# A change to a kernel

A Trainium2 kernel in raw Bass. Each change is traced through the code before it is run; then its result is given, and at the end why.

## The inputs

From the reference program:

~~~python
kernel_name = 'mk_conv_preact_d2_conv_nchw512_r4_cc65c7'
~~~

The reference program's inputs, by name, type and shape:

~~~text
x: float32 [32, 128, 16, 16]
L0_conv_grid1: float32 [128, 12]
L0_conv_base_w1: float32 [16, 128]
L0_conv_spline_w1: float32 [16, 128, 8]
L0_conv_scaler1: float32 [16, 128]
L0_conv_grid2: float32 [16, 12]
L0_conv_base_w2: float32 [128, 16]
L0_conv_spline_w2: float32 [128, 16, 8]
L0_conv_scaler2: float32 [128, 16]
L1_conv_w_pw1: float32 [256, 128]
L1_conv_w_pw2: float32 [128, 256]
L1_conv_star_scale: float32 [1]
L1_conv_star_bias: float32 [1]
L1_conv_rw_fc1_w: float32 [64, 128, 1, 1]
L1_conv_rw_fc1_b: float32 [64]
L1_conv_rw_conv_w: float32 [64, 64, 1, 1]
L1_conv_rw_conv_b: float32 [64]
L1_conv_rw_fc2_w: float32 [1024, 64, 1, 1]
L1_conv_rw_fc2_b: float32 [1024]
L1_conv_sp_fc1_w: float32 [64, 128, 3, 3]
L1_conv_sp_fc1_b: float32 [64]
L1_conv_sp_fc2_w: float32 [1024, 64, 3, 3]
L1_conv_sp_fc2_b: float32 [1024]
L1_conv_complex_weights: float32 [16, 9, 4, 2]
L1_conv_spatial_weights: float32 [16, 16, 4]
~~~

## The kernel

This version passes the check below. Parts that the changes do not touch are left out, as marked.

~~~python
from contextlib import ExitStack
import numpy as np
import concourse.bass as bass
from concourse import mybir
F32 = mybir.dt.float32
F16 = mybir.dt.float16
BF16 = mybir.dt.bfloat16
I32 = mybir.dt.int32
ALU = mybir.AluOpType
ACT = mybir.ActivationFunctionType
AX = mybir.AxisListType.X
P = 128
NB = 32
C = 128
SIDE = 16
HW = SIDE * SIDE
MED = 2 * C
NF = 4
HID = 64
TAPS = 9
PAD = SIDE + 2
KH = 16
KNOTS = 12
ORDER = 3
NK = KNOTS - 1 - ORDER
GROUP = 4
EPS = 1e-5
FMAX = 3.4028235e38
# ... lines 29 to 32 left out
LEFT_PART = [0, 0, 0, 1, 1, 2]
RIGHT_PART = [0, 1, 2, 0, 1, 0]
X_CHUNKS = 8
HALF = NB // 2
# ... lines 37 to 40 left out
    half = SIDE // 2
# ... lines 42 to 51 left out
    half = SIDE // 2
    fs = half + 1
    ident = np.eye(P)
    group = np.kron(np.eye(P // GROUP), np.full((GROUP, GROUP), 1.0 / GROUP))
# ... lines 56 to 62 left out
        for part, (ky, kx) in enumerate((fa, fb)):
# ... lines 64 to 80 left out
        self.eng, self.sem, self.base, self.n = eng, sem, 0, 0
    def did(self, ins):
        ins.then_inc(self.sem, 1)
        self.n += 1
    def settle(self):
        self.eng.wait_ge(self.sem, self.base + self.n)
    def then(self, ins):
        self.did(ins)
        self.settle()
# ... lines 90 to 94 left out
EARLY = {"ident": P, "group": P, "grid1": KNOTS, "spline1": NK * KH, "base1": KH, "scaler1": KH}
# ... lines 96 to 102 left out
def build(nc, x, early, kan2, later, sym, branch_r, branch_s, out):
    ctx = ExitStack()
    with ctx:
# ... lines 106 to 109 left out
        def sem(name):
            return ctx.enter_context(nc.semaphore(name))
# ... lines 112 to 119 left out
        ident, group = of(early_sb, EARLY, "ident"), of(early_sb, EARLY, "group")
        grid1_sb, grid2_sb = of(early_sb, EARLY, "grid1"), of(kan2_sb, KAN2, "grid2")
        kan1_t = early_sb[:, columns(EARLY, "spline1").start:columns(EARLY, "base1").stop].rearrange("c (k o) -> c k o", o=KH)
        kan2_t = kan2_sb[:, columns(KAN2, "spline2").start:columns(KAN2, "base2").stop].rearrange("c (k o) -> c k o", o=C)
# ... lines 124 to 138 left out
        conv_h, conv_l = (w[:, 0:(TAPS + 1) * HID].rearrange("p (t o) -> p t o", o=HID) for w in (split_h, split_l))
        pw1_h, pw1_l = (w[:, spans[2]] for w in (split_h, split_l))
        maxima = sb("maxima", [P, 3])
        maxima_t = sb("maxima_t", [3, P])
        maxima_d = sb("maxima_d", [3, 3])
        w_max = sb("w_max", [P, 3])
        w_inv = sb("w_inv", [P, 3])
        ones = sb("ones", [3, P])
        ident_b = sb("ident_b", [P, P], BF16)
        coef = sb("coef", [P, 4, NB])
        eps = sb("eps", [P, 1])
# ... lines 150 to 152 left out
        stats = sb("stats", [P, NB, 6])
        mean = sb("mean", [P, NB])
        var = sb("var", [P, NB])
        g_mean = sb("g_mean", [P, NB])
        small = sb("small", [P, 8, NB])
        nan_mask = sb("nan_mask", [P, NB], I32)
        k_inv = sb("k_inv", [P, 2, ORDER, KNOTS - 1])
        k_den = sb("k_den", [P, 2, ORDER, KNOTS - 1])
        k_in = sb("k_in", [P, 3, NB])
        k_dist = sb("k_dist", [P, KNOTS, NB])
        k_ge = sb("k_ge", [P, KNOTS, NB])
        k_rel = sb("k_rel", [P, ORDER, KNOTS - 1, NB])
        k_bas = sb("k_bas", [P, KNOTS - 1, NB])
        k_t = sb("k_t", [P, KNOTS - 1, NB])
        k_u = sb("k_u", [P, KNOTS - 1, NB])
        k_rhs = sb("k_rhs", [P, NK + 1, NB])
        zpads = sb("zpads", [P, 2, 2, IT, PAD, PAD], F16)
        zpad = [zpads[:, u] for u in range(2)]
# ... lines 171 to 188 left out
        rt_cols = sb("rt_cols", [P, NB, 2, P], BF16)
# ... lines 190 to 194 left out
        y_sb = sb("y_sb", [P, 2, C])
        folded = sb("folded", [P, 2, P])
        waves = sb("waves", [P, 2, P])
        bank = [ps(f"bank{n}", [P, 512])[:, :] for n in range(8)]
        mixed_slot = bank[4].rearrange("p (m a s) -> p m a s", m=2, a=2)
        mixed_pixel = bank[3].rearrange("p (m s) -> p m s", m=2)
        in_x = [sem(f"in_x{n}") for n in range(X_CHUNKS)]
        in_early, in_kan2, in_later, in_sym, in_branch = (sem(n) for n in (
            "in_early", "in_kan2", "in_later", "in_sym", "in_branch"))
        zeroed, const_set, kan_w_ready, inv_ready = (sem(n) for n in ("zeroed", "const_set", "kan_w_ready", "inv_ready"))
        dve_step, pool_step = sem("dve_step"), sem("pool_step")
        max_cols, max_rows, max_diag, max_done, max_ready = (sem(n) for n in (
# ... lines 207 to 217 stand in the diff
        r2_kept, win_ready = sem("r2_kept"), sem("win_ready")
        sums_ready, logits_done, copied, turned, soft_in, soft_exp = (sem(n) for n in (
            "sums_ready", "logits_done", "copied", "turned", "soft_in", "soft_exp"))
        rt_ready, rt_dup, rt_done, rt_out = sem("rt_ready"), sem("rt_dup"), sem("rt_done"), sem("rt_out")
        v_done, relu_ready, sq_ready, xp_ready, eo_ready = (sem(n) for n in (
            "v_done", "relu_ready", "sq_ready", "xp_ready", "eo_ready"))
        dft_done, xt_done, w_done, spec_ready, sw_ready = (sem(n) for n in (
            "dft_done", "xt_done", "w_done", "spec_ready", "sw_ready"))
        terms_ready, prod_ready, qt_ready, y_done, y_ready = (sem(n) for n in (
            "terms_ready", "prod_ready", "qt_ready", "y_done", "y_ready"))
        sp_done, sp_added, folded_done, folded_ready, waves_ready, fin_ready, stored = (sem(n) for n in (
            "sp_done", "sp_added", "folded_done", "folded_ready", "waves_ready", "fin_ready", "stored"))
        def one(ap, n):
# ... lines 231 to 236 stand in the diff
            k = NB // X_CHUNKS
            def load(n):
# ... lines 239 to 248 stand in the diff
            out_v = out.rearrange("b c h w -> c b (h w)")
            with sp.Fori(0, NB) as i:
                sp.wait_ge(fin_ready, i + 1)
                sp.dma_start(one(out_v, i), one(x_all, i)).then_inc(stored, 16)
            sp.wait_ge(stored, 16 * NB)
        @block.gpsimd
        def _(pool):
            steps = Steps(pool, pool_step)
            pool.memset(f_cols[:, :, :], 0.0).then_inc(zeroed, 1)
            pool.memset(zpads[:, :, :, :, :, :], 0.0).then_inc(zeroed, 1)
            pool.memset(win_p[:, :, :], 0.0).then_inc(zeroed, 1)
            pool.memset(r2_p[:, :], 0.0).then_inc(zeroed, 1)
            pool.memset(t_im[:, :, :, :], 0.0).then_inc(zeroed, 1)
# ... lines 262 to 268 stand in the diff
            for part in range(3):
                steps.then(pool.tensor_copy(f_part[:, part, :, :], f_res[:, :, :]))
                if part < 2:
                    steps.then(pool.tensor_tensor(f_res[:, :, :], f_res[:, :, :], f_part[:, part, :, :], ALU.subtract))
            pool.wait_ge(zeroed, 1)
            for g in range(GROUPS):
                for branch in range(2):
# ... lines 276 to 292 stand in the diff
                    pool.wait_ge(y_done, i)
                halved = [t[:, :, :, :].rearrange("p m a (o s) -> p m a o s", o=2) for t in (t_re, t_im)]
                pool.tensor_tensor(prod[:, :, :, 0, :], halved[0][:, :, 0], halved[1][:, :, 1], ALU.subtract).then_inc(prod_ready, 1)
                pool.tensor_tensor(prod[:, :, :, 1, :], halved[0][:, :, 1], halved[1][:, :, 0], ALU.add).then_inc(prod_ready, 1)
            def unfold(i):
# ... lines 298 to 300 left out
                pool.tensor_tensor(waves[:, 0, :], folded[:, 0, :], folded[:, 1, :], ALU.add).then_inc(waves_ready, 1)
                pool.tensor_tensor(waves[:, 1, :], folded[:, 0, :], folded[:, 1, :], ALU.subtract).then_inc(waves_ready, 1)
                pool.wait_ge(waves_ready, 2 * i + 2)
                pool.wait_ge(sp_added, i + 1)
                pool.tensor_tensor(one(x_all, i), one(x_all, i), waves[:, :, :].rearrange("p u s -> p (u s)"), ALU.add).then_inc(fin_ready, 1)
# ... lines 306 to 308 left out
            with pool.Fori(2, NB) as i:
                products(i)
                unfold(i - 1)
            unfold(NB - 1)
        @block.scalar
# ... lines 314 to 341 stand in the diff
                    act.wait_ge(rw1_done, it - 1)
                    act.wait_ge(z_kept, 2 * it - 2)
                for k in range(IT):
                    b = it * IT + k
                    act.activation(zpad[u][:, 0, k, 1:SIDE + 1, 1:SIDE + 1],
                                   one(x_all, b).rearrange("p (h w) -> p h w", w=SIDE), ACT.Identity,
                                   bias=one(coef[:, 3, :].unsqueeze(2), b),
                                   scale=one(coef[:, 2, :].unsqueeze(2), b)).then_inc(zh_ready, 1)
            def hidden(it, u):
                act.wait_ge(rw1_done, it + 1)
                if not isinstance(it, int) or it >= 1:
                    act.wait_ge(rwc_done, it)
                act.activation(r1[:, :], bank[2 + u], ACT.Relu, bias=bias_col[:, 1:2], scale=w_max[:, 1:2]).then_inc(r1_ready, 1)
                act.wait_ge(conv_done, it + 1)
                if not isinstance(it, int) or it >= 1:
                    act.wait_ge(win_ready, it)
                    act.wait_ge(r2_kept, it)
                act.activation(s1[:, :, :, :].rearrange("p j h w -> p (j h w)"), bank[u], ACT.Relu,
                               bias=bias_col[:, 0:1], scale=w_max[:, 0:1]).then_inc(s1_ready, 1)
                act.wait_ge(rwc_done, it + 1)
                if not isinstance(it, int) or it >= 1:
                    act.wait_ge(r2_ready, 2 * it)
                for j in range(2):
# ... lines 365 to 379 stand in the diff
                    act.wait_ge(turned, 1)
                act.activation(by_image[:, :, :].rearrange("p s m -> p (s m)"), bank[7 - half], ACT.Identity).then_inc(copied, 1)
            def exponentials(half):
                act.wait_ge(soft_in, half + 1)
                act.activation(logit, logit, ACT.Exp).then_inc(soft_exp, 1)
            def repeated_parts(half):
                for g in range(GROUPS):
                    part = LEFT_PART[g]
                    if g != LEFT_PART.index(part):
                        act.wait_ge(rt_ready, 3 * half + part + 1)
                        act.activation(rt_cols[:, half * HALF:(half + 1) * HALF, :, g * 8:g * 8 + 8].rearrange("p b m c -> p c m b"),
                                       rt_part[part][:, :, :].rearrange("p (c m) b -> p c m b", m=2), ACT.Identity).then_inc(rt_dup, 1)
# ... lines 392 to 415 left out
            def y_copy(i):
                act.wait_ge(y_done, i + 1)
                if not isinstance(i, int) or i >= 1:
                    act.wait_ge(folded_done, i)
                act.activation(y_sb[:, :, :].rearrange("p a d -> p (a d)"), bank[1][:, 0:2 * C], ACT.Identity).then_inc(y_ready, 1)
            def folded_copy(i):
                act.wait_ge(folded_done, i + 1)
# ... lines 423 to 429 stand in the diff
            hidden(6, 0)
            exponentials(0)
            relu_square(0)
            repeated_parts(0)
            hidden(7, 1)
# ... lines 435 to 464 left out
        def _(dve):
# ... lines 466 to 470 left out
            tt(kan1_t[:, 0:NK, :], kan1_t[:, 0:NK, :],
               scaler1_sb.unsqueeze(1).broadcast_to([C, NK, KH]), ALU.mult).then_inc(kan_w_ready, 1)
            dve.tensor_copy(ident_b[:, :], ident).then_inc(const_set, 1)
            def inverses(layer, n, grid):
                for k in range(1, ORDER + 1):
                    steps.did(tt(k_den[0:n, layer, k - 1, 0:KNOTS - k], grid[:, k:KNOTS], grid[:, 0:KNOTS - k], ALU.subtract))
                steps.settle()
                for k in range(1, ORDER + 1):
                    last = dve.reciprocal(k_inv[0:n, layer, k - 1, 0:KNOTS - k], k_den[0:n, layer, k - 1, 0:KNOTS - k])
                    if k < ORDER:
                        steps.did(last)
                last.then_inc(inv_ready, 1)
            inverses(0, C, grid1_sb)
            dve.wait_ge(in_kan2, 16)
            inverses(1, KH, grid2_sb)
            def statistics(n):
# ... lines 487 to 570 stand in the diff
                    steps.did(dve.tensor_scalar(z32[:, k, :], one(x_all, base + k), one(cza.unsqueeze(2), base + k),
                                                one(czb.unsqueeze(2), base + k), ALU.mult, ALU.add))
                steps.settle()
                dve.wait_ge(zh_ready, base + IT)
                inner = zpad[u][:, :, :, 1:SIDE + 1, 1:SIDE + 1]
                z4 = z32[:, :, :].rearrange("p k (h w) -> p k h w", w=SIDE)
                tt(inner[:, 1], z4, inner[:, 0], ALU.subtract).then_inc(zl_ready, 1)
                for k in range(IT):
                    steps.did(dve.tensor_scalar(one(x_all, base + k), one(x_all, base + k), one(ca.unsqueeze(2), base + k),
                                                one(cb.unsqueeze(2), base + k), ALU.mult, ALU.add))
                steps.settle()
                dve.wait_ge(zl_ready, it + 1)
                kept = z_all[:, bass.ds(base, IT), :, :] if not isinstance(base, int) else z_all[:, base:base + IT, :, :]
                for part in range(2):
                    dve.tensor_copy(kept[:, :, part, :].rearrange("p k (h w) -> p k h w", w=SIDE),
                                    inner[:, part]).then_inc(z_kept, 1)
            def windows(it):
                dve.wait_ge(s1_ready, it + 1)
                flat = s1[:, :, :, :].rearrange("p j h w -> p (j h) w")
                mid = rows[:, 1, :, :].rearrange("p j h -> p (j h)")
                steps.then(dve.tensor_reduce(mid, flat, AX, ALU.add))
                steps.did(tt(rows[:, 0, :, :], rows[:, 1, :, :], s1[:, :, :, SIDE - 1], ALU.subtract))
                steps.then(tt(rows[:, 2, :, :], rows[:, 1, :, :], s1[:, :, :, 0], ALU.subtract))
                def at(ky):
                    w = win[:, ky]
                    return w[:, :, it, :] if isinstance(it, int) else w[:, :, bass.ds(it, 1), :].squeeze(2)
                steps.then(dve.tensor_reduce(at(1), rows[:, :, :, :], AX, ALU.add))
                steps.did(tt(at(0), at(1), rows[:, :, :, SIDE - 1], ALU.subtract))
                tt(at(2), at(1), rows[:, :, :, 0], ALU.subtract).then_inc(win_ready, 1)
                dve.wait_ge(win_ready, it + 1)
                steps.settle()
                dve.wait_ge(r2_ready, 2 * it + 2)
# ... lines 603 to 617 stand in the diff
                if half:
                    dve.wait_ge(logits_done, 1)
                its = slice(half * NIT // 2, (half + 1) * NIT // 2)
                dve.wait_ge(r2_kept, its.stop)
                win_b = win_p[:, :, :].rearrange("p q (n g j) -> p q n g j", g=2, j=2)[:, :, its]
                taps = win[:, :, :, :, :].rearrange("p a b n j -> p (a b) n j")[:, :, its]
                r2_b = r2_p[:, :].rearrange("p (n g j) -> p n g j", g=2, j=2)[:, its]
                for g in range(2):
                    rows_g = slice(HID * g, HID * g + HID)
                    for u in range(2):
                        rows_u = slice(HID * u, HID * u + HID)
                        dve.tensor_scalar(win_b[rows_u, 0:4, :, g, :], taps[rows_g, u:8:2], 1.0 / HW, None, ALU.mult).then_inc(sums_ready, 1)
                    dve.tensor_scalar(win_b[HID:P, 4, :, g, :], taps[rows_g, 8], 1.0 / HW, None, ALU.mult).then_inc(sums_ready, 1)
                    dve.tensor_scalar(r2_b[:, :, g, :], r2_sum[rows_g, its, :], 1.0 / HW, None, ALU.mult).then_inc(sums_ready, 1)
# ... lines 632 to 673 left out
            def terms(i):
# ... lines 675 to 679 left out
                tt(t_re[:, :, :, 2:P], spec[:, :, :, 2:P], mixed_slot[:, :, 0, 2:P].unsqueeze(2).broadcast_to(wide_shape), ALU.mult).then_inc(terms_ready, 1)
                tt(t_im[:, :, :, 2:P], spec[:, :, :, 2:P], mixed_slot[:, :, 1, 2:P].unsqueeze(2).broadcast_to(wide_shape), ALU.mult).then_inc(terms_ready, 1)
                tt(t_re[:, :, :, 0:2], spec[:, :, :, 0:2], mixed_slot[:, :, :, 0:2], ALU.mult).then_inc(terms_ready, 1)
            def spatial(i):
                dve.wait_ge(sw_ready, i + 1)
                dve.wait_ge(xt_done, i + 1)
                if not isinstance(i, int) or i >= 1:
                    dve.wait_ge(sp_done, i)
                tt(qt[:, :, :], bank[5].rearrange("p (m s) -> p m s", m=2), swt[:, :, :], ALU.mult).then_inc(qt_ready, 1)
            def finish(i):
# ... lines 690 to 696 stand in the diff
            windows(6)
            routing(0)
            halves(0)
            windows(7)
# ... lines 701 to 725 left out
        def _(pe):
            mm = pe.matmul
            def turn(dst, src, n):
                return pe.transpose(dst, src, ident[0:n, 0:n])
            pe.wait_ge(in_sym, 16)
            for part in range(2):
                for k in range(4):
                    u, c = divmod(k, 2)
# ... lines 734 to 788 stand in the diff
            def logits(half):
                pe.wait_ge(in_branch, 32)
                pe.wait_ge(sums_ready, 8 * (half + 1))
                for p in range(PAIRS):
                    for f in range(NF):
                        mm(bank[7 - half][NB * f:NB * f + NB, 0:MED], win_p[:, p, :], sp_t[:, p, f, :],
                           start=(p == 0), stop=(p == PAIRS - 1))
                for f in range(NF):
                    last = mm(bank[7 - half][NB * f:NB * f + NB, MED:2 * MED], r2_p[:, :], rwf_t[:, f, :], start=True, stop=True)
                last.then_inc(logits_done, 1)
            def turn_logits(half):
                pe.wait_ge(copied, half + 1)
                dst = bank[7 - half][:, 0:16 * HALF].rearrange("p (s f m b) -> p s m f b", s=2, f=NF, m=2)
                pick = ident.rearrange("p (f b) -> p f b", f=NF)[:, :, half * HALF:(half + 1) * HALF]
                for s in range(2):
                    for m in range(2):
                        last = mm(dst[:, s, m], by_image[:, s, m * P:(m + 1) * P], pick, start=True, stop=True)
# ... lines 806 to 808 left out
            def expand(i):
# ... lines 810 to 812 left out
                for t in range(2):
                    cols = slice(t * P, (t + 1) * P)
                    for n, (part, w) in enumerate(((0, pw1_h), (1, pw1_h), (0, pw1_l))):
                        last = mm(bank[0][:, t * MED:(t + 1) * MED], z[:, part, cols], w, start=(n == 0), stop=(n == 2))
                last.then_inc(v_done, 1)
            def transform(i):
# ... lines 819 to 821 left out
                dst = bank[2].rearrange("p (m a s) -> p m a s", m=2, a=2)
                for odd in range(2):
                    for m in range(2):
                        last = mm(dst[:, m, :, 64 * odd:64 * odd + 64], eo[:, odd, m * P:(m + 1) * P], forward[:, odd, :, :],
# ... lines 826 to 829 left out
                for m in range(2):
                    for t in range(2):
                        last = turn(bank[5][:, m * HW + t * P:m * HW + (t + 1) * P], xp[:, t, m * P:(m + 1) * P], P)
                last.then_inc(xt_done, 1)
            def mix(i):
# ... lines 835 to 838 left out
                for m in range(2):
                    for side in range(2):
                        last = mm(bank[4 - side][:, m * HW:(m + 1) * HW], route[:, m, :], filters[:, side * HW:(side + 1) * HW],
                                  start=True, stop=True)
                last.then_inc(w_done, 1)
            def turn_route(i):
# ... lines 845 to 852 left out
                for m in range(2):
                    last = mm(bank[7][:, m * P:(m + 1) * P], cols[:, m, :], ident_b[:, :], start=True, stop=True)
                last.then_inc(rt_done, 1)
            def reduce(i):
# ... lines 857 to 859 left out
                for odd in range(2):
                    for m in range(2):
                        last = mm(bank[1][:, odd * C:(odd + 1) * C], prod[:, m, odd].rearrange("p a s -> p (a s)"), pw2_t[:, m, :],
                                  start=(m == 0), stop=(m == 1))
                last.then_inc(y_done, 1)
            def compose(i, turned_routes):
# ... lines 866 to 868 left out
                for m in range(2):
                    last = mm(bank[6][:, 0:HW], pw2_t[:, m, :], qt[:, m, :], start=(m == 0), stop=(m == 1))
# ... lines 871 to 875 left out
                for odd in range(2):
                    last = mm(bank[7][:, (2 + odd) * P:(3 + odd) * P], y_sb[:, odd, :], inverse[:, odd, :], start=True, stop=True)
# ... lines 878 to 967 left out
~~~

## The check

Each version is built for the chip and then run in the instruction-level simulator with its race detector on. The run must end, and the outputs must be finite and agree with the reference within bounds. A version can fail by a data race, a semaphore race, a deadlock, NaN or inf, wrong values, a read of memory that it has not written, or a refusal by the build. The simulator fills memory that was never written with NaN and refuses most reads of bytes that still belong to an earlier tile.

## Change 1, to the kernel above

~~~diff
--- before.py
+++ after.py
@@ -207,11 +207,11 @@
             "max_cols", "max_rows", "max_diag", "max_done", "max_ready"))
         scaled, split_hi, split_lo = sem("scaled"), sem("split_hi"), sem("split_lo")
         filt_done, filt_copied, filt_cols, filt_ready = (sem(n) for n in ("filt_done", "filt_copied", "filt_cols", "filt_ready"))
-        dist_ready, rel_ready = sem("dist_ready"), sem("rel_ready")
-        gm_in, gm_out = sem("gm_in"), sem("gm_out")
-        var_ready, std_ready = sem("var_ready"), sem("std_ready")
-        kan_in, kan_sig, kan_rhs, kan_done = sem("kan_in"), sem("kan_sig"), sem("kan_rhs"), sem("kan_done")
-        coef_ready = sem("coef_ready")
+        dist_ready, rel_ready, gm_in, gm_out, var_ready, std_ready, kan_in, kan_sig, kan_rhs, kan_done, coef_ready = (
+            [sem(f"{name}{half}") for half in range(2)] for name in (
+                "dist_ready", "rel_ready", "gm_in", "gm_out", "var_ready", "std_ready", "kan_in", "kan_sig",
+                "kan_rhs", "kan_done", "coef_ready"))
+        tables_set = sem("tables_set")
         zh_ready, zl_ready, z_kept = sem("zh_ready"), sem("zl_ready"), sem("z_kept")
         rw1_done, conv_done, rwc_done = sem("rw1_done"), sem("conv_done"), sem("rwc_done")
         r1_ready, s1_ready, r2_ready = sem("r1_ready"), sem("s1_ready"), sem("r2_ready")
@@ -231,6 +231,10 @@
             if isinstance(n, int):
                 return ap[:, n]
             return ap[:, bass.ds(n, 1)].squeeze(1)
+        def half_of(half):
+            return slice(half * HALF, (half + 1) * HALF)
+        kan_bank = [bank[6], bank[7]]
+        gm_var, gm_mean, kan_hid, kan_out = ([b[:, n * HALF:(n + 1) * HALF] for b in kan_bank] for n in (0, 2, 4, 6))
         block = ctx.enter_context(nc.Block())
         @block.sync
         def _(sp):
@@ -239,10 +243,10 @@
                 sp.dma_start(x_all[:, n * k:(n + 1) * k, :],
                              x[n * k:(n + 1) * k].rearrange("b c h w -> c b (h w)")).then_inc(in_x[n], 16)
             sp.dma_start(early_sb[:, :], early).then_inc(in_early, 16)
-            for n in range(6):
+            for n in range(X_CHUNKS // 2):
                 load(n)
             sp.dma_start(later_sb[:, :], later).then_inc(in_later, 16)
-            for n in range(6, X_CHUNKS):
+            for n in range(X_CHUNKS // 2, X_CHUNKS):
                 load(n)
             sp.dma_start(rwf_t[:, :, :], branch_r.rearrange("i (f m) -> i f m", f=NF)).then_inc(in_branch, 16)
             sp.dma_start(sp_t[:, :, :, :], branch_s.rearrange("i (q f m) -> i q f m", q=PAIRS, f=NF)).then_inc(in_branch, 16)
@@ -262,7 +266,6 @@
             pool.wait_ge(in_kan2, 16)
             pool.tensor_tensor(kan2_t[:, 0:NK, :], kan2_t[:, 0:NK, :],
                                scaler2_sb.unsqueeze(1).broadcast_to([KH, NK, C]), ALU.mult).then_inc(kan_w_ready, 1)
-            pool.memset(rt_cols[:, :, :, :], 0.0).then_inc(zeroed, 1)
             pool.wait_ge(filt_copied, 1)
             pool.wait_ge(in_later, 16)
             steps.then(pool.tensor_copy(f_res[:, 2:4, :], sw_nat))
@@ -276,17 +279,22 @@
                     sides = slice(2 * branch, 2 * branch + 2)
                     col = g * 8 + (1 - branch) * NF
                     pool.tensor_copy(f_cols[:, sides, col:col + NF], f_part[:, RIGHT_PART[g], sides, :]).then_inc(filt_cols, 1)
+            def places(half, layer):
+                n = (C, KH)[layer]
+                images = half_of(half)
+                pool.wait_ge(inv_ready, 2)
+                pool.wait_ge(dist_ready[half], layer + 1)
+                for k in range(1, ORDER + 1):
+                    m = KNOTS - k
+                    pool.tensor_tensor(k_rel[0:n, k - 1, 0:m, images], k_dist[0:n, 0:m, images],
+                                       k_inv[0:n, layer, k - 1, 0:m].unsqueeze(2).broadcast_to([n, m, HALF]), ALU.mult).then_inc(rel_ready[half], 1)
+            places(0, 0)
             pool.wait_ge(split_hi, 1)
             pool.tensor_tensor(split_l[:, :], split_src, split_h[:, :], ALU.subtract).then_inc(split_lo, 1)
-            def places(layer, n):
-                pool.wait_ge(inv_ready, 2)
-                pool.wait_ge(dist_ready, layer + 1)
-                for k in range(1, ORDER + 1):
-                    m = KNOTS - k
-                    pool.tensor_tensor(k_rel[0:n, k - 1, 0:m, :], k_dist[0:n, 0:m, :],
-                                       k_inv[0:n, layer, k - 1, 0:m].unsqueeze(2).broadcast_to([n, m, NB]), ALU.mult).then_inc(rel_ready, 1)
-            places(0, C)
-            places(1, KH)
+            places(0, 1)
+            places(1, 0)
+            places(1, 1)
+            pool.memset(rt_cols[:, :, :, :], 0.0).then_inc(zeroed, 1)
             def products(i):
                 pool.wait_ge(terms_ready, 3 * i + 3)
                 if not isinstance(i, int) or i >= 1:
@@ -314,28 +322,36 @@
         def _(act):
             act.dma_start(kan2_sb[:, :], kan2).then_inc(in_kan2, 16)
             act.dma_start(sym_all[:, :], sym).then_inc(in_sym, 16)
+            act.wait_ge(const_set, 1)
+            act.activation(small[:, 0, 0:1], eps[:, 0:1], ACT.Sqrt).then_inc(tables_set, 1)
+            act.wait_ge(tables_set, 1)
             act.wait_ge(filt_done, 1)
             act.activation(f_res[:, 0:2, :], bank[5][:, 0:2 * NF].rearrange("p (a f) -> p a f", a=2), ACT.Identity).then_inc(filt_copied, 1)
+            def deviation(half, n):
+                act.wait_ge(const_set, 1)
+                act.wait_ge(var_ready[half], n)
+                act.activation(small[:, 0, half_of(half)], gm_var[half], ACT.Sqrt, bias=eps[:, 0:1]).then_inc(std_ready[half], 1)
+            def sigmoid_sum(half, layer):
+                n, sums = ((KH, kan_hid), (C, kan_out))[layer]
+                act.wait_ge(kan_done[half], layer + 1)
+                act.activation(k_in[0:n, 1, half_of(half)], sums[half][0:n, :], ACT.Sigmoid).then_inc(kan_sig[half], 1)
+            def sigmoid_in(half, layer):
+                n = (C, KH)[layer]
+                act.wait_ge(kan_in[half], layer + 1)
+                act.activation(k_in[0:n, 1, half_of(half)], k_in[0:n, 0, half_of(half)], ACT.Sigmoid).then_inc(kan_sig[half], 1)
+            deviation(0, 1)
+            sigmoid_in(0, 0)
             act.wait_ge(max_ready, 1)
             for n, span in enumerate(spans):
                 act.activation(later_sb[:, span], later_sb[:, span], ACT.Identity, scale=w_inv[:, n:n + 1]).then_inc(scaled, 1)
             act.wait_ge(scaled, 3)
             act.activation(split_h[:, :], split_src, ACT.Identity).then_inc(split_hi, 1)
+            sigmoid_sum(0, 0)
+            sigmoid_in(0, 1)
             act.wait_ge(filt_done, 2)
             act.activation(filters[:, :], bank[4].bitcast(BF16)[:, 0:512], ACT.Identity).then_inc(filt_ready, 1)
-            act.wait_ge(const_set, 1)
-            act.wait_ge(var_ready, 1)
-            act.activation(small[:, 0, :], bank[6][:, 0:NB], ACT.Sqrt, bias=eps[:, 0:1]).then_inc(std_ready, 1)
-            act.wait_ge(kan_in, 1)
-            act.activation(k_in[:, 1, :], k_in[:, 0, :], ACT.Sigmoid).then_inc(kan_sig, 1)
-            act.wait_ge(kan_done, 1)
-            act.activation(k_in[0:KH, 1, :], bank[7][0:KH, 0:NB], ACT.Sigmoid).then_inc(kan_sig, 1)
-            act.wait_ge(kan_in, 2)
-            act.activation(k_in[0:KH, 1, :], k_in[0:KH, 0, :], ACT.Sigmoid).then_inc(kan_sig, 1)
-            act.wait_ge(kan_done, 2)
-            act.activation(k_in[:, 1, :], bank[7][:, 64:64 + NB], ACT.Sigmoid).then_inc(kan_sig, 1)
-            act.wait_ge(var_ready, 2)
-            act.activation(small[:, 0, :], bank[6][:, 0:NB], ACT.Sqrt, bias=eps[:, 0:1]).then_inc(std_ready, 1)
+            sigmoid_sum(0, 1)
+            deviation(0, 2)
             def z_high(it, u):
                 if not isinstance(it, int) or it >= 2:
                     act.wait_ge(conv_done, it - 1)
@@ -365,15 +381,23 @@
                     act.activation(r2[:, j, :], bank[5 + u][:, j * HW:(j + 1) * HW], ACT.Relu,
                                    bias=bias_col[:, 2:3], accum_out=r2_pair[:, j:j + 1]).then_inc(r2_ready, 1)
             act.wait_ge(zeroed, 2)
-            act.wait_ge(coef_ready, 1)
+            act.wait_ge(coef_ready[0], 1)
             z_high(0, 0)
             z_high(1, 1)
+            deviation(1, 1)
+            sigmoid_in(1, 0)
             hidden(0, 0)
+            sigmoid_sum(1, 0)
+            sigmoid_in(1, 1)
+            z_high(2, 0)
+            sigmoid_sum(1, 1)
+            deviation(1, 2)
+            act.wait_ge(coef_ready[1], 1)
             with act.Fori(1, 3) as j:
-                z_high(2 * j, 0)
                 hidden(2 * j - 1, 1)
                 z_high(2 * j + 1, 1)
                 hidden(2 * j, 0)
+                z_high(2 * j + 2, 0)
             def logits_copy(half):
                 act.wait_ge(logits_done, half + 1)
                 if half:
@@ -423,7 +447,6 @@
                 if not isinstance(i, int) or i >= 1:
                     act.wait_ge(waves_ready, 2 * i)
                 act.activation(folded[:, :, :].rearrange("p u s -> p (u s)"), bank[7][:, 2 * P:], ACT.Identity).then_inc(folded_ready, 1)
-            z_high(6, 0)
             hidden(5, 1)
             logits_copy(0)
             z_high(7, 1)
@@ -487,84 +510,115 @@
                 dve.wait_ge(in_x[n], 16)
                 for b in range(n * NB // X_CHUNKS, (n + 1) * NB // X_CHUNKS):
                     steps.did(dve.bn_stats(stats[:, b, :], x_all[:, b, :]))
-            for n in range(6):
+            t0, t1, t2, t3, t4, t5 = (small[:, n, :] for n in range(1, 7))
+            def channel_stats(half):
+                images = half_of(half)
+                m_e, m_o, v_e, v_o = (stats[:, images, n] for n in (1, 4, 2, 5))
+                steps.settle()
+                steps.did(tt(t0[:, images], m_e, m_o, ALU.add))
+                steps.did(tt(t1[:, images], m_e, m_o, ALU.subtract))
+                steps.did(tt(t2[:, images], v_e, v_o, ALU.add))
+                steps.settle()
+                dve.tensor_scalar(mean[:, images], t0[:, images], 0.5, None, ALU.mult).then_inc(gm_in[half], 1)
+                steps.then(dve.scalar_tensor_tensor(out=t3[:, images], in0=t1[:, images], scalar=0.25, in1=t1[:, images],
+                                                    op0=ALU.mult, op1=ALU.mult))
+                steps.did(dve.scalar_tensor_tensor(out=var[:, images], in0=t2[:, images], scalar=1.0 / HW, in1=t3[:, images],
+                                                   op0=ALU.mult, op1=ALU.add))
+                dve.wait_ge(gm_in[half], 1)
+            def group_spread(half, n):
+                images = half_of(half)
+                dve.wait_ge(gm_out[half], n)
+                steps.did(dve.tensor_copy(g_mean[:, images], gm_mean[half]))
+                steps.then(tt(t0[:, images], mean[:, images], gm_mean[half], ALU.subtract))
+                steps.then(tt(t4[:, images], t0[:, images], t0[:, images], ALU.mult))
+                tt(t5[:, images], t4[:, images], var[:, images], ALU.add).then_inc(gm_in[half], 1)
+            def inverse_deviation(half, n):
+                images = half_of(half)
+                dve.wait_ge(std_ready[half], n)
+                steps.then(dve.reciprocal(small[:, 7, images], small[:, 0, images]))
+            def kan_input(half):
+                images = half_of(half)
+                inverse_deviation(half, 1)
+                steps.then(tt(t1[:, images], t0[:, images], small[:, 7, images], ALU.mult))
+                steps.did(tt(nan_mask[:, images], t1[:, images], t1[:, images], ALU.is_equal))
+                steps.then(dve.memset(t2[:, images], 0.0))
+                steps.then(dve.copy_predicated(t2[:, images], nan_mask[:, images], t1[:, images]))
+                dve.tensor_scalar(k_in[:, 0, images], t2[:, images], FMAX, -FMAX, ALU.min, ALU.max).then_inc(kan_in[half], 1)
+                dve.wait_ge(kan_in[half], 1)
+            def kan_layer(half, layer):
+                n, grid = ((C, grid1_sb), (KH, grid2_sb))[layer]
+                images = half_of(half)
+                s = k_in[0:n, 0, images].unsqueeze(1)
+                full = [n, KNOTS, HALF]
+                tt(k_dist[0:n, :, images], s.broadcast_to(full), grid.unsqueeze(2).broadcast_to(full), ALU.subtract).then_inc(dist_ready[half], 1)
+                dve.wait_ge(dist_ready[half], layer + 1)
+                steps.then(dve.tensor_scalar(k_ge[0:n, :, images], k_dist[0:n, :, images], 0.0, None, ALU.is_ge))
+                steps.then(dve.scalar_tensor_tensor(out=k_bas[0:n, :, images], in0=k_dist[0:n, 1:KNOTS, images], scalar=0.0,
+                                                    in1=k_ge[0:n, 0:KNOTS - 1, images], op0=ALU.is_lt, op1=ALU.mult))
+                for k in range(1, ORDER + 1):
+                    m = KNOTS - k
+                    dve.wait_ge(rel_ready[half], ORDER * layer + k)
+                    steps.then(tt(k_t[0:n, 0:m, images], k_rel[0:n, k - 1, 0:m, images], k_bas[0:n, 0:m, images], ALU.mult))
+                    steps.then(tt(k_u[0:n, 0:m - 1, images], k_t[0:n, 0:m - 1, images], k_t[0:n, 1:m, images], ALU.subtract))
+                    if k < ORDER:
+                        steps.then(tt(k_bas[0:n, 0:m - 1, images], k_u[0:n, 0:m - 1, images], k_bas[0:n, 1:m, images], ALU.add))
+                    else:
+                        tt(k_rhs[0:n, 0:NK, images], k_u[0:n, 0:NK, images], k_bas[0:n, 1:m, images], ALU.add).then_inc(kan_rhs[half], 1)
+                dve.wait_ge(kan_sig[half], 1 + 2 * layer)
+                tt(k_rhs[0:n, NK, images], k_in[0:n, 0, images], k_in[0:n, 1, images], ALU.mult).then_inc(kan_rhs[half], 1)
+            def kan_hidden(half):
+                images = half_of(half)
+                dve.wait_ge(kan_sig[half], 2)
+                tt(k_in[0:KH, 0, images], kan_hid[half][0:KH, :], k_in[0:KH, 1, images], ALU.mult).then_inc(kan_in[half], 1)
+                dve.wait_ge(kan_in[half], 2)
+            def image_coefficients(half):
+                ca, cb = (coef[:, n, half_of(half)] for n in range(2))
+                images = half_of(half)
+                dve.wait_ge(kan_sig[half], 4)
+                steps.then(tt(t1[:, images], k_in[:, 1, images], small[:, 7, images], ALU.mult))
+                steps.did(dve.tensor_scalar(ca, t1[:, images], 1.0, None, ALU.add))
+                steps.then(dve.scalar_tensor_tensor(out=cb, in0=g_mean[:, images], scalar=-1.0, in1=t1[:, images], op0=ALU.mult, op1=ALU.mult))
+                steps.did(tt(t2[:, images], ca, mean[:, images], ALU.mult))
+                steps.then(tt(t3[:, images], ca, ca, ALU.mult))
+                steps.did(tt(var[:, images], t3[:, images], var[:, images], ALU.mult))
+                tt(mean[:, images], t2[:, images], cb, ALU.add).then_inc(gm_in[half], 1)
+                dve.wait_ge(gm_in[half], 3)
+                steps.settle()
+            def z_coefficients(half):
+                images = half_of(half)
+                ca, cb, cza, czb = (coef[:, n, images] for n in range(4))
+                inverse_deviation(half, 2)
+                steps.did(tt(cza, ca, small[:, 7, images], ALU.mult))
+                steps.then(tt(t1[:, images], cb, g_mean[:, images], ALU.subtract))
+                tt(czb, t1[:, images], small[:, 7, images], ALU.mult).then_inc(coef_ready[half], 1)
+                dve.wait_ge(coef_ready[half], 1)
+            for n in range(X_CHUNKS // 2):
                 statistics(n)
+            channel_stats(0)
+            group_spread(0, 1)
             dve.wait_ge(in_later, 16)
             for n, span in enumerate(spans):
                 dve.tensor_reduce(maxima[:, n:n + 1], later_sb[:, span], AX, ALU.max, apply_absolute_value=True).then_inc(max_cols, 1)
+            kan_input(0)
+            kan_layer(0, 0)
+            dve.wait_ge(max_rows, 1)
+            steps.then(dve.tensor_reduce(maxima_t[:, 0:1], bank[0][0:3, 128:256], AX, ALU.max))
+            dve.tensor_scalar(maxima_d[:, :], ident[0:3, 0:3], maxima_t[:, 0:1], None, ALU.mult).then_inc(max_diag, 1)
+            statistics(4)
+            dve.wait_ge(max_done, 1)
+            steps.then(dve.tensor_scalar(w_max[:, :], bank[0][:, 256:259], 1e-30, None, ALU.max))
+            dve.reciprocal(w_inv[:, :], w_max[:, :]).then_inc(max_ready, 1)
+            kan_hidden(0)
+            kan_layer(0, 1)
+            statistics(5)
+            image_coefficients(0)
             statistics(6)
-            dve.wait_ge(max_rows, 1)
-            steps.then(dve.tensor_reduce(maxima_t[:, 0:1], bank[6][0:3, 128:256], AX, ALU.max))
-            dve.tensor_scalar(maxima_d[:, :], ident[0:3, 0:3], maxima_t[:, 0:1], None, ALU.mult).then_inc(max_diag, 1)
+            group_spread(0, 2)
             statistics(7)
-            dve.wait_ge(max_done, 1)
-            steps.then(dve.tensor_scalar(w_max[:, :], bank[6][:, 256:259], 1e-30, None, ALU.max))
-            dve.reciprocal(w_inv[:, :], w_max[:, :]).then_inc(max_ready, 1)
-            steps.settle()
-            m_e, m_o, v_e, v_o = stats[:, :, 1], stats[:, :, 4], stats[:, :, 2], stats[:, :, 5]
-            t0, t1, t2, t3, t4, t5 = (small[:, n, :] for n in range(1, 7))
-            steps.did(tt(t0, m_e, m_o, ALU.add))
-            steps.did(tt(t1, m_e, m_o, ALU.subtract))
-            steps.did(tt(t2, v_e, v_o, ALU.add))
-            steps.settle()
-            dve.tensor_scalar(mean[:, :], t0, 0.5, None, ALU.mult).then_inc(gm_in, 1)
-            steps.then(dve.scalar_tensor_tensor(out=t3, in0=t1, scalar=0.25, in1=t1, op0=ALU.mult, op1=ALU.mult))
-            steps.did(dve.scalar_tensor_tensor(out=var[:, :], in0=t2, scalar=1.0 / HW, in1=t3, op0=ALU.mult, op1=ALU.add))
-            def group_norm(n, m, v, centred):
-                dve.wait_ge(gm_out, n)
-                steps.did(dve.tensor_copy(g_mean[:, :], bank[6][:, 64:64 + NB]))
-                steps.then(tt(centred, m, bank[6][:, 64:64 + NB], ALU.subtract))
-                steps.then(tt(t4, centred, centred, ALU.mult))
-                tt(t5, t4, v, ALU.add).then_inc(gm_in, 1)
-                dve.wait_ge(std_ready, n)
-                steps.then(dve.reciprocal(small[:, 7, :], small[:, 0, :]))
-            group_norm(1, mean[:, :], var[:, :], t0)
-            steps.then(tt(t1, t0, small[:, 7, :], ALU.mult))
-            steps.did(tt(nan_mask[:, :], t1, t1, ALU.is_equal))
-            steps.then(dve.memset(t2, 0.0))
-            steps.then(dve.copy_predicated(t2, nan_mask[:, :], t1))
-            dve.tensor_scalar(k_in[:, 0, :], t2, FMAX, -FMAX, ALU.min, ALU.max).then_inc(kan_in, 1)
-            dve.wait_ge(kan_in, 1)
-            def kan_layer(layer, n, grid):
-                s = k_in[0:n, 0, :].unsqueeze(1)
-                full = [n, KNOTS, NB]
-                tt(k_dist[0:n, :, :], s.broadcast_to(full), grid.unsqueeze(2).broadcast_to(full), ALU.subtract).then_inc(dist_ready, 1)
-                dve.wait_ge(dist_ready, layer + 1)
-                steps.then(dve.tensor_scalar(k_ge[0:n, :, :], k_dist[0:n, :, :], 0.0, None, ALU.is_ge))
-                steps.then(dve.scalar_tensor_tensor(out=k_bas[0:n, :, :], in0=k_dist[0:n, 1:KNOTS, :], scalar=0.0,
-                                                    in1=k_ge[0:n, 0:KNOTS - 1, :], op0=ALU.is_lt, op1=ALU.mult))
-                for k in range(1, ORDER + 1):
-                    m = KNOTS - k
-                    dve.wait_ge(rel_ready, ORDER * layer + k)
-                    steps.then(tt(k_t[0:n, 0:m, :], k_rel[0:n, k - 1, 0:m, :], k_bas[0:n, 0:m, :], ALU.mult))
-                    steps.then(tt(k_u[0:n, 0:m - 1, :], k_t[0:n, 0:m - 1, :], k_t[0:n, 1:m, :], ALU.subtract))
-                    if k < ORDER:
-                        steps.then(tt(k_bas[0:n, 0:m - 1, :], k_u[0:n, 0:m - 1, :], k_bas[0:n, 1:m, :], ALU.add))
-                    else:
-                        tt(k_rhs[0:n, 0:NK, :], k_u[0:n, 0:NK, :], k_bas[0:n, 1:m, :], ALU.add).then_inc(kan_rhs, 1)
-                dve.wait_ge(kan_sig, 1 + 2 * layer)
-                tt(k_rhs[0:n, NK, :], k_in[0:n, 0, :], k_in[0:n, 1, :], ALU.mult).then_inc(kan_rhs, 1)
-            kan_layer(0, C, grid1_sb)
-            dve.wait_ge(kan_sig, 2)
-            tt(k_in[0:KH, 0, :], bank[7][0:KH, 0:NB], k_in[0:KH, 1, :], ALU.mult).then_inc(kan_in, 1)
-            dve.wait_ge(kan_in, 2)
-            kan_layer(1, KH, grid2_sb)
-            dve.wait_ge(kan_sig, 4)
+            channel_stats(1)
+            z_coefficients(0)
+            group_spread(1, 1)
             ca, cb, cza, czb = (coef[:, n, :] for n in range(4))
-            steps.then(tt(t1, k_in[:, 1, :], small[:, 7, :], ALU.mult))
-            steps.did(dve.tensor_scalar(ca, t1, 1.0, None, ALU.add))
-            steps.then(dve.scalar_tensor_tensor(out=cb, in0=g_mean[:, :], scalar=-1.0, in1=t1, op0=ALU.mult, op1=ALU.mult))
-            steps.did(tt(t2, ca, mean[:, :], ALU.mult))
-            steps.then(tt(t3, ca, ca, ALU.mult))
-            steps.did(tt(var[:, :], t3, var[:, :], ALU.mult))
-            tt(mean[:, :], t2, cb, ALU.add).then_inc(gm_in, 1)
-            dve.wait_ge(gm_in, 3)
-            steps.settle()
-            group_norm(2, mean[:, :], var[:, :], t0)
-            steps.did(tt(cza, ca, small[:, 7, :], ALU.mult))
-            steps.then(tt(t1, cb, g_mean[:, :], ALU.subtract))
-            steps.then(tt(czb, t1, small[:, 7, :], ALU.mult))
-            dve.tensor_copy(eps[:, :], eps[:, :]).then_inc(coef_ready, 1)
             def z_low(it, u):
                 base = it * IT
                 for k in range(IT):
@@ -603,15 +657,23 @@
                 dve.tensor_copy(one(r2_sum, it), r2_pair[:, :]).then_inc(r2_kept, 1)
             z_low(0, 0)
             z_low(1, 1)
+            kan_input(1)
+            kan_layer(1, 0)
             windows(0)
+            kan_hidden(1)
+            kan_layer(1, 1)
+            z_low(2, 0)
+            image_coefficients(1)
+            group_spread(1, 2)
+            z_coefficients(1)
             start = steps.base + steps.n
             per = 2 * (2 * IT + 5)
             with dve.Fori(1, 3) as j:
                 steps.enter(start - per, j, per)
-                z_low(2 * j, 0)
                 windows(2 * j - 1)
                 z_low(2 * j + 1, 1)
                 windows(2 * j)
+                z_low(2 * j + 2, 0)
             steps.leave(start, 2, per)
             def image_sums(half):
                 dve.wait_ge(zeroed, 4)
@@ -690,7 +752,6 @@
                 dve.wait_ge(sp_done, i + 1)
                 tt(one(x_all, i), bank[6][:, 0:HW], one(x_all, i), ALU.add).then_inc(sp_added, 1)
             image_sums(0)
-            z_low(6, 0)
             windows(5)
             z_low(7, 1)
             logits(0)
@@ -734,55 +795,85 @@
                     last = mm(bank[5][:, part * NF:(part + 1) * NF], sym_sb[:, u, c, part * P:(part + 1) * P],
                               cw_sb[:, u, c:2 * NF:2], start=(k == 0), stop=(k == 3))
             last.then_inc(filt_done, 1)
+            def group_means(half, n):
+                pe.wait_ge(gm_in[half], 2 * n - 1)
+                mm(gm_mean[half], group, mean[:, half_of(half)], start=True, stop=True).then_inc(gm_out[half], 1)
+            def group_variances(half, n):
+                pe.wait_ge(gm_in[half], 2 * n)
+                mm(gm_var[half], group, small[:, 6, half_of(half)], start=True, stop=True).then_inc(var_ready[half], 1)
+            def kan_sums(half, layer):
+                n, w, dst, outputs = ((C, kan1_t, kan_hid[half], KH), (KH, kan2_t, kan_out[half], C))[layer]
+                pe.wait_ge(kan_w_ready, 2)
+                for k in range(NK + 1):
+                    if k in (0, NK):
+                        pe.wait_ge(kan_rhs[half], 2 * layer + 1 + k // NK)
+                    for o in range(0, outputs, 32):
+                        outs = slice(o, min(o + 32, outputs))
+                        last = mm(dst[outs, :], w[:, k, outs], k_rhs[0:n, k, half_of(half)], start=(k == 0), stop=(k == NK))
+                last.then_inc(kan_done[half], 1)
             pe.wait_ge(in_early, 16)
+            group_means(0, 1)
             pe.wait_ge(max_cols, 3)
-            turn(bank[6][0:3, 128:256], maxima[:, :], P).then_inc(max_rows, 1)
+            turn(bank[0][0:3, 128:256], maxima[:, :], P).then_inc(max_rows, 1)
+            group_variances(0, 1)
+            kan_sums(0, 0)
             pe.wait_ge(max_diag, 1)
             pe.wait_ge(const_set, 3)
-            mm(bank[6][:, 256:259], ones[:, :], maxima_d[:, :], start=True, stop=True).then_inc(max_done, 1)
+            mm(bank[0][:, 256:259], ones[:, :], maxima_d[:, :], start=True, stop=True).then_inc(max_done, 1)
             pe.wait_ge(filt_cols, 2 * GROUPS)
             for n in range(4):
                 last = pe.transpose(bank[4].bitcast(BF16)[:, n * P:(n + 1) * P], f_cols[:, n, :], ident_b[:, :])
             last.then_inc(filt_done, 1)
-            def group_means(n):
-                pe.wait_ge(gm_in, 2 * n - 1)
-                mm(bank[6][:, 64:64 + NB], group, mean[:, :], start=True, stop=True).then_inc(gm_out, 1)
-                pe.wait_ge(gm_in, 2 * n)
-                mm(bank[6][:, 0:NB], group, small[:, 6, :], start=True, stop=True).then_inc(var_ready, 1)
-            group_means(1)
-            pe.wait_ge(kan_w_ready, 2)
-            for layer, (n, w, dst) in enumerate(((C, kan1_t, bank[7][0:KH, 0:NB]), (KH, kan2_t, bank[7][:, 64:64 + NB]))):
-                for k in range(NK + 1):
-                    if k in (0, NK):
-                        pe.wait_ge(kan_rhs, 2 * layer + 1 + k // NK)
-                    last = mm(dst, w[:, k, :], k_rhs[0:n, k, :], start=(k == 0), stop=(k == NK))
-                last.then_inc(kan_done, 1)
-            group_means(2)
+            kan_sums(0, 1)
+            group_means(0, 2)
+            group_variances(0, 2)
+            group_means(1, 1)
+            group_variances(1, 1)
             pe.wait_ge(split_lo, 1)
-            def branches(it, u):
+            passes = ((conv_h, 0), (conv_l, 0), (conv_h, 1))
+            def pointwise(it, u):
                 pe.wait_ge(zl_ready, it + 1)
                 if not isinstance(it, int) or it >= 2:
                     pe.wait_ge(r1_ready, it - 1)
                     pe.wait_ge(s1_ready, it - 1)
                     pe.wait_ge(r2_ready, 2 * it - 2)
-                passes = ((conv_h, 0), (conv_l, 0), (conv_h, 1))
                 for n, (w, part) in enumerate(passes):
                     for g in range(2):
                         last = mm(bank[2 + u][HID * g:HID * g + HID, :], w[:, TAPS, :],
                                   zpad[u][:, part, 2 * g:2 * g + 2, 1:SIDE + 1, 1:SIDE + 1], start=(n == 0), stop=(n == 2))
                 last.then_inc(rw1_done, 1)
-                for n, (w, part) in enumerate(passes):
-                    for t in range(TAPS):
-                        dy, dx = divmod(t, 3)
-                        for g in range(2):
-                            last = mm(bank[u][HID * g:HID * g + HID, :], w[:, t, :],
-                                      zpad[u][:, part, 2 * g:2 * g + 2, dy:dy + SIDE, dx:dx + SIDE],
-                                      start=(n == 0 and t == 0), stop=(n == 2 and t == TAPS - 1))
-                last.then_inc(conv_done, 1)
+            def taps(u, n):
+                w, part = passes[n]
+                for t in range(TAPS):
+                    dy, dx = divmod(t, 3)
+                    for g in range(2):
+                        last = mm(bank[u][HID * g:HID * g + HID, :], w[:, t, :],
+                                  zpad[u][:, part, 2 * g:2 * g + 2, dy:dy + SIDE, dx:dx + SIDE],
+                                  start=(n == 0 and t == 0), stop=(n == 2 and t == TAPS - 1))
+                if n == 2:
+                    last.then_inc(conv_done, 1)
+            def second_pointwise(it, u):
                 pe.wait_ge(r1_ready, it + 1)
                 mm(bank[5 + u], rwc_t, r1[:, :], start=True, stop=True).then_inc(rwc_done, 1)
-            branches(0, 0)
-            branches(1, 1)
+            def branches(it, u):
+                pointwise(it, u)
+                for n in range(3):
+                    taps(u, n)
+                second_pointwise(it, u)
+            pointwise(0, 0)
+            taps(0, 0)
+            taps(0, 1)
+            kan_sums(1, 0)
+            taps(0, 2)
+            second_pointwise(0, 0)
+            pointwise(1, 1)
+            taps(1, 0)
+            kan_sums(1, 1)
+            taps(1, 1)
+            group_means(1, 2)
+            taps(1, 2)
+            group_variances(1, 2)
+            second_pointwise(1, 1)
             with pe.Fori(1, 3) as j:
                 branches(2 * j, 0)
                 branches(2 * j + 1, 1)
~~~

### Trace

1. Hunks in order.
   - Semaphores: eleven single ones become pairs indexed by half, plus `tables_set`.
   - `half_of` and `kan_bank = [bank[6], bank[7]]`: half 0 uses bank 6 and half 1 bank 7, columns 0:16 var, 32:48 mean, 64:80 hidden, 96:112 out.
   - Sync: `later` is loaded after four x chunks.
   - Pool: the `rt_cols` memset moves last; four `places` calls.
   - Scalar: Sqrt warm-up, per-half helpers, `z_high(2j+2, 0)` at the loop's end.
   - Vector: per-half helpers, maxima in bank 0, z_low rotated the same way.
   - Tensor: per-half matmuls, conv split into `pointwise`, `taps` and `second_pointwise`, kan sums in 32-row blocks.

2. Semaphores and names. The pairs add 11 and `tables_set` one more. The printed names come nowhere near the 256 that the Trainium skill's overview gives. The generator for `gm_var, gm_mean, kan_hid, kan_out` is unpacked at once, so each `n` is correct. SBUF does not grow.

3. Does the warm-up read a written `eps`? ACT waits `const_set` 1 and reads `eps[:, 0:1]`. The eps memset is in left-out lines; the shown third increment is `ident_b`. The old code used the same value 1 before its eps read, but there a `var_ready` wait also ordered it. So the order of the two unseen memsets matters more now. It cannot be decided from the printed lines; value 1 names eps as first by intent. The write to `small[:, 0, 0:1]` is settled by `act.wait_ge(tables_set, 1)`.

4. Pool memset move. The `zeroed` order was f_cols, zpads, win_p, r2_p, t_im, rt_cols; it is still sixth among the printed ones. Waits for 1, 2 and 4 keep their meaning.

5. Start-up dependencies, half 0.
   - DVE does statistics 0..3, then `channel_stats(0)` with gm_in 1. PE writes the mean (gm_out 1). DVE copies it and subtracts; `steps.then` settles both reads before t5 raises gm_in to 2.
   - DVE reduces the maxima (max_cols 3). PE turns into bank 0, then writes the variance in bank 6 (var_ready 1). ACT has passed `filt_done` 1 and `filt_copied`, and gives std_ready 1.
   - DVE raises kan_in 1 and dist_ready 1. Pool gets `filt_copied`, builds f_cols and runs `places(0, 0)` before waiting on `split_hi`, so rel_ready reaches 3. ACT gives kan_sig 1, and kan_rhs becomes 2.
   - DVE reads bank 0 after max_rows and raises max_diag. PE runs `kan_sums(0, 0)`, then the bank 0 product. DVE raises max_ready; ACT scales and splits, then gives kan_sig 2.
   - kan_in 2, dist_ready 2 and Pool `places(0, 1)` follow after split_l, which needs only `split_hi`. No cycle here.

6. Half 0, layer 1. ACT waits `filt_done` 2, which PE raises after filt_cols 12, all issued by Pool before `places(0, 0)`. `kan_sums(0, 1)` waits kan_rhs 3 and 4, kan_sig becomes 4, and `image_coefficients(0)` makes gm_in 3. PE `group_means(0, 2)` waits 3, DVE answers with 4, and PE waits 4. ACT raises std_ready to 2. PE then wants gm_in[1] 1, which DVE raises in `channel_stats(1)`, with no wait on PE's later work.

7. Can engines meet in bank 6? Columns do not matter, since the PSUM page says the same bank and quadrant collide. Mean reads end before gm_in 2. The ACT variance read ends before std_ready and hence before kan_rhs. ACT reads hidden first and DVE reads it after kan_sig 2; the next PE write waits kan_rhs 3. The ACT read of out precedes kan_sig 4 and gm_in 3. The same chain holds in bank 7. `second_pointwise(1, 1)` writes bank 6 after r1_ready 2, later on ACT than `deviation(0, 2)`; DVE's last mean read precedes gm_in 4, which PE waited for.

8. Bank 0. The w_max read ends before max_ready; max_ready leads to scaled, split_hi and split_lo, and PE waits split_lo before `taps(0, 0)`. That order holds.

9. Do the accumulation groups keep their bits? `kan_sums(1, 0)` sits between `taps(0, 1)` and `taps(0, 2)`, but it writes bank 7 and taps write bank 0. `kan_sums(1, 1)` and `group_means(1, 2)` interleave with bank 1 in the same manner. Within `kan_sums`, layer 1 starts at partitions 0, 32, 64 and 96, one quadrant each, and a start clears only the quadrants written. Layer 0 covers 0:16. Each operand is legal: K is 128 or 16 and the output starts are multiples of 32.

10. Reuse of kan buffers. k_rel layer 1 is written after dist_ready 2, which follows settled DVE reads of layer 0. k_dist is rewritten after rel_ready 3. k_rhs layer 1 is written after kan_done 1 through kan_sig 2. `k_in[0:16, 1]` is rewritten by `sigmoid_in(half, 1)` only after kan_in 2. Halves use disjoint columns.

11. Arithmetic by half. `image_coefficients` uses small 7 from the first deviation. t0 of half 1 is made in `group_spread(1, 1)` and read in `kan_input(1)`; between them z_low writes only z32, zpads, x_all and z_all. cza is settled by the following `steps.then`; czb carries coef_ready, so the dropped eps copy is not needed.

12. Half 1 interleaved with the conv.
    - ACT order: z_high 0, 1, deviation, sigmoid_in, hidden 0, sigmoid_sum, sigmoid_in, z_high 2, sigmoid_sum, deviation.
    - DVE order: z_low 0, 1, kan_input, layer 0, windows 0, kan_hidden, layer 1, z_low 2, image_coefficients, group_spread, z_coefficients.
    - hidden 0 needs conv_done 1, which needs kan_rhs[1] 2, produced before windows 0. kan_sig[1] 2 follows hidden 0, which needs rw1_done and rwc_done but not DVE's windows 0. z_high 2 needs conv_done 1 and z_kept 2, both already reached. kan_done[1] 2 needs only pointwise 1 and taps; zl_ready is 2.
    - `deviation(1, 2)` needs gm_in[1] 4 from DVE, and DVE needs gm_out[1] 2, issued before `taps(1, 2)`. It closes without a cycle.

13. Loops. Trip j=1: windows 1, z_low 3, windows 2, z_low 4; trip j=2 (last): windows 3, z_low 5, windows 4, z_low 6. ACT matches: hidden 1, z_high 3, hidden 2, z_high 4; then 3, 5, 4, 6. PE branches 2 finds zl_ready 3 before the loop; branches 5 wants 6, reached mid trip 2. z_high 6 wants conv_done 5 and z_kept 10, both available. Steps per trip: two z_low of 8 and two windows of 5, total 26, equal to `2 * (2 * IT + 5)`. On ACT, the coefficients of images 16 and up are first used by z_high 4, after `coef_ready[1]`. The removed z 6 calls after the loop match the last trip.

14. Forecast. No printed line leads to a fault. The riskiest access is PE's `second_pointwise(1, 1)` into bank 6 where half 0's statistics lived, closed by `pe.wait_ge(r1_ready, it + 1)` and the gm_in 4 wait. The residual doubt is the unseen order of `const_set` ahead of the early eps read. The version should pass.

Verdict before the run: it passes the check (chance of passing: 86 in 100).

### Result

The version passed the check.

## Why change 1 passed

A near version deadlocked:

~~~text
DeadlockException: Deadlock detected!
simulate(): machine quiescent with 22 timeline(s) still parked — deadlock:
  core 0 I-136: parked on SemWait { wait: SyncWait { sync_type: semaphore, id: 132, ant_name: Some("dist_ready1"), wait_mode: sem_ge_imm, wait_value: Some(1), wait_reg: None }, receive_overhead_ns: 35 }
  core 0 I-1738: parked on SemWait { wait: SyncWait { sync_type: semaphore, id: 136, ant_name: Some("gm_in1"), wait_mode: sem_ge_imm, wait_value: Some(1), wait_reg: None }, receive_overhead_ns: 29 }
[cut]
~~~

From that version to this one:

~~~diff
--- before.py
+++ after.py
@@ -353,5 +353,4 @@
             sigmoid_sum(0, 1)
             deviation(0, 2)
-            deviation(1, 1)
             def z_high(it, u):
                 if not isinstance(it, int) or it >= 2:
@@ -386,4 +385,5 @@
             z_high(0, 0)
             z_high(1, 1)
+            deviation(1, 1)
             sigmoid_in(1, 0)
             hidden(0, 0)
@@ -616,5 +616,7 @@
             group_spread(0, 2)
             statistics(7)
+            channel_stats(1)
             z_coefficients(0)
+            group_spread(1, 1)
             ca, cb, cza, czb = (coef[:, n, :] for n in range(4))
             def z_low(it, u):
@@ -655,6 +657,4 @@
                 dve.tensor_copy(one(r2_sum, it), r2_pair[:, :]).then_inc(r2_kept, 1)
             z_low(0, 0)
-            channel_stats(1)
-            group_spread(1, 1)
             z_low(1, 1)
             kan_input(1)
~~~

Half 1's first statistics are woven into the first convolution steps, so ACT and DVE must place them compatibly around `z_high(0, 0)` and `z_low(0, 0)`. In the passing version ACT issues both first `z_high` calls, then `deviation(1, 1)`. DVE issues `channel_stats(1)` and `group_spread(1, 1)` before `z_low(0, 0)`. Neither engine waits there for work that the other has placed behind its own wait.

The near version had both orders reversed. ACT reached `deviation(1, 1)` first and waited for `var_ready[1]` 1. PE raises that only after gm_in[1] 2, the last increment of `group_spread(1, 1)`. DVE had placed that after `z_low(0, 0)`, which stops at `dve.wait_ge(zh_ready, base + IT)`, value 4, and those increments came from `z_high(0, 0)`, behind ACT's wait. This closes a cycle.

The message fits. I-1738 on `gm_in1` 1 is likely PE in `group_means(1, 1)`, and I-136 on `dist_ready1` 1 is likely Pool in `places(1, 0)`. Pool is a victim, while PE's wait is part of the cycle; the cut list does not show the ACT and DVE entries. By the code, either of the two repairs alone, ACT's or DVE's, would break this cycle (not run). The rule comes from the code: each engine works through its waits in program order.

On a chip. No chip run of this version is shown, and a pass in the simulator leaves that open.

The trace in hindsight. The outcome was forecast correctly. Step 12 decided the interleaving by listing both engine orders, but it never tested `deviation(1, 1)` against the `zh_ready` wait of `z_low(0, 0)`, the edge on which the near version died. Step 6 followed PE and DVE there, without ACT.

Step 12 is false in "kan_done[1] 2 needs only pointwise 1 and taps": `kan_sums(1, 1)` also waits for kan_rhs[1] 3 and 4, and 4 needs kan_sig[1] 3. Those come from `sigmoid_in(1, 1)` and `kan_layer(1, 1)`, both placed ahead of `z_high(2, 0)` and `z_low(2, 0)`, so no cycle results.

Step 3 rested on left-out lines; the pass shows no unwritten or racing `eps` read in the simulator. Step 6's filt_cols 12 takes GROUPS as 6, whose definition is not printed.

To carry over. When a second half's statistics are interleaved with a pipeline across in-order engines, draw each moved wait to its producer and check that the producer is not behind a wait for something the first engine issues later. Do this for every engine in the chain, here ACT, PE and DVE together.
